# A change to a kernel

A Trainium2 kernel in Tile for eight cores. Each change is traced through the code before it is run; then its result is given, and at the end why.

## The inputs

From the reference program:

~~~python
kernel_name = 'mk_flamingo_gated_d1_seqx_r4_59b707'
~~~

The reference program's inputs, by name, type and shape, before any split over the cores:

~~~text
x: bfloat16 [4, 512, 256]
ctx_1024: bfloat16 [4, 512, 256]
g_xattn: bfloat16 [1]
g_ffn: bfloat16 [1]
L0_xattn_wq: bfloat16 [256, 256]
L0_xattn_bq: bfloat16 [256]
L0_xattn_wk: bfloat16 [256, 256]
L0_xattn_bk: bfloat16 [256]
L0_xattn_wv: bfloat16 [256, 256]
L0_xattn_bv: bfloat16 [256]
L0_ffn_Wq: bfloat16 [256, 256]
L0_ffn_Wk_c: bfloat16 [256, 64]
L0_ffn_Wv_c: bfloat16 [256, 64]
L0_ffn_Wk: bfloat16 [64, 256]
L0_ffn_Wv: bfloat16 [64, 256]
L0_ffn_Wo: bfloat16 [256, 256]
L0_ffn_W_shared_in: bfloat16 [256, 1024]
L0_ffn_W_shared_out: bfloat16 [512, 256]
L0_ffn_W1_shared: bfloat16 [256, 1024]
L0_ffn_W2_experts: bfloat16 [8, 512, 256]
L0_ffn_Wg_gate: bfloat16 [256, 2]
L0_ffn_We_gate: bfloat16 [256, 8]
L0_ffn_group_bias: bfloat16 [2]
L0_ffn_expert_bias: bfloat16 [8]
L0_ffn_norm1_w: bfloat16 [256]
L0_ffn_norm2_w: bfloat16 [256]
~~~

## The kernel

This version passes the check below.

~~~python
import numpy as np
import ml_dtypes
import concourse.bass as bass
import concourse.tile as tile
from concourse.masks import make_identity
from concourse import mybir
from concourse.libnrt import (
    PhysicalAddress,
    get_dma_mask_from_physical,
    logical_to_physical_core_id,
)
from concourse.kernels.custom_comms.operand import DstId, remote_transfer
F32 = mybir.dt.float32
F16 = mybir.dt.float16
BF = mybir.dt.bfloat16
AF = mybir.ActivationFunctionType
OP = mybir.AluOpType
AX = mybir.AxisListType
BATCH = ("core_a", "core_b")
def input_shard_spec():
    return {
        "x": (BATCH, "hbm", None),
        "ctx_1024": (BATCH, None, None),
    }
def _tables():
    ident = np.eye(128)
    mask = np.zeros((128, 4, 128), np.float32)
    for h in range(8):
        mask[h * 16:(h + 1) * 16, h % 4, :] = 1
    p = np.arange(128) % 16
    inv = 1.0 / 10000.0 ** (np.arange(0, 16, 2, dtype=np.float32) / 16)
    ang = np.arange(512, dtype=np.float32)[None, :] * inv[p // 2][:, None].astype(np.float32)
    rope = np.stack([np.cos(ang), np.sin(ang)], 1).reshape(128, 2, 2, 256)
    rope = np.ascontiguousarray(rope.transpose(2, 0, 1, 3)).astype(np.float32)
    return ident, mask, rope
def _engines(mask, n, skip=0):
    es = [e for e in range(16) if mask >> e & 1 and not skip >> e & 1][:n]
    assert len(es) == n
    return sum(1 << e for e in es)
SHIFT1 = 10.0
SHIFT2 = 40.0
SUM_MAX = 1e25
class Kern:
    def __init__(self, tc, ins, outs):
        self.tc, self.nc, self.ins, self.outs = tc, tc.nc, ins, outs
    def load(self):
        nc, ins, cp = self.nc, self.ins, self.cp
        _, mask, rope = _tables()
        t = lambda shape, dt, name: cp.tile(shape, dt, name=name)
        I = lambda k: ins["L0_xattn_" + k]
        Fn = lambda k: ins["L0_ffn_" + k]
        bc = lambda ap, n: ap[:].rearrange("(o n) -> o n", o=1).broadcast_to([128, n])
        rows = lambda ap: ap[:, :].rearrange("(c p) o -> p c o", p=128)
        self.x_bf = t([128, 2, 256], BF, "x_bf")
        nc.sync.dma_start(out=self.x_bf[:], in_=ins["x"][0].rearrange("(c p) d -> p c d", p=128))
        self.wnat = {k: t([128, 2, 256], BF, "n" + k) for k in ("wk", "wq", "wv")}
        nc.scalar.dma_start(out=self.wnat["wk"][:], in_=rows(I("wk")))
        nc.sync.dma_start(out=self.wnat["wq"][:], in_=rows(I("wq")))
        self.ctx = t([128, 4, 256], BF, "ctx")
        nc.sync.dma_start(out=self.ctx[:], in_=ins["ctx_1024"][0].rearrange("(c p) d -> p c d", p=128))
        self.bias = t([128, 3, 256], BF, "bias")
        nc.sync.dma_start(out=self.bias[:, 1, :], in_=bc(I("bk"), 256))
        nc.sync.dma_start(out=self.bias[:, 0, :], in_=bc(I("bq"), 256))
        self.mask = t([128, 4, 128], F16, "mask")
        nc.sync.dma_start(out=self.mask[:], in_=nc.inline_tensor(mask.astype(np.float16), name="hmask")[:])
        nc.sync.dma_start(out=self.wnat["wv"][:], in_=rows(I("wv")))
        nc.sync.dma_start(out=self.bias[:, 2, :], in_=bc(I("bv"), 256))
        self.warm = t([128, 1], F32, "warm")
        nc.vector.memset(self.warm[:], 0.0)
        nc.scalar.activation(self.warm[:], self.warm[:], AF.Exp)
        self.ident = t([128, 128], BF, "ident")
        make_identity(nc, self.ident[:])
        self.identh = t([128, 128], F16, "identh")
        nc.gpsimd.tensor_copy(self.identh[:], self.ident[:])
        self.eps = t([128, 1], F32, "eps")
        nc.vector.memset(self.eps[:], 1e-6)
        self.mhalf = t([128, 2], F32, "mhalf")
        nc.gpsimd.memset(self.mhalf[:], -0.5)
        self.avg = t([128, 1], BF, "avg")
        nc.vector.memset(self.avg[:], 1.0 / 128)
        self.idle = t([128, 512], BF, "idle")
        nc.vector.memset(self.idle[:], 0.0)
        self.keep_warm(6)
        self.one = t([128, 1], BF, "one")
        nc.vector.memset(self.one[:], 1.0)
        self.g = t([128, 2], BF, "g")
        self.tg = t([128, 2], F32, "tg")
    def load_late(self):
        nc, ins, cp = self.nc, self.ins, self.cp
        rope = _tables()[2]
        t = lambda shape, dt, name: cp.tile(shape, dt, name=name)
        Fn = lambda k: ins["L0_ffn_" + k]
        bc = lambda ap, n: ap[:].rearrange("(o n) -> o n", o=1).broadcast_to([128, n])
        rows = lambda ap: ap[:, :].rearrange("(c p) o -> p c o", p=128)
        self.Wc = t([128, 2, 128], BF, "Wc")
        nc.sync.dma_start(out=self.Wc[:, :, 0:64], in_=rows(Fn("Wk_c")))
        nc.sync.dma_start(out=self.Wc[:, :, 64:128], in_=rows(Fn("Wv_c")))
        self.Wkv = t([128, 256], BF, "Wkv")
        nc.sync.dma_start(out=self.Wkv[0:64, :], in_=Fn("Wk")[:, :])
        nc.sync.dma_start(out=self.Wkv[64:128, :], in_=Fn("Wv")[:, :])
        self.Wq = t([128, 2, 256], BF, "Wq")
        nc.sync.dma_start(out=self.Wq[:], in_=rows(Fn("Wq")))
        self.rope = t([128, 2, 256], F32, "rope")
        half = nc.sync.partition_id() % 2
        rt = nc.inline_tensor(rope, name="ropetab")
        nc.sync.dma_start(out=self.rope[:], in_=rt[bass.ds(half, 1)].rearrange("o p a t -> (o p) a t"))
        self.Wo = t([128, 2, 256], BF, "Wo")
        nc.sync.dma_start(out=self.Wo[:], in_=rows(Fn("Wo")))
        nc.gpsimd.dma_start(out=self.g[:, 0:1], in_=bc(ins["g_xattn"], 1))
        nc.gpsimd.dma_start(out=self.g[:, 1:2], in_=bc(ins["g_ffn"], 1))
        self.n1 = t([128, 256], BF, "n1")
        nc.gpsimd.dma_start(out=self.n1[:], in_=bc(Fn("norm1_w"), 256))
        self.n2 = t([128, 256], BF, "n2")
        nc.gpsimd.dma_start(out=self.n2[:], in_=bc(Fn("norm2_w"), 256))
        self.Wg = t([128, 2, 10], BF, "Wg")
        nc.gpsimd.dma_start(out=self.Wg[:, :, 0:2], in_=rows(Fn("Wg_gate")))
        nc.gpsimd.dma_start(out=self.Wg[:, :, 2:10], in_=rows(Fn("We_gate")))
        self.gb = t([128, 10], BF, "gb")
        nc.gpsimd.dma_start(out=self.gb[:, 0:2], in_=bc(Fn("group_bias"), 2))
        nc.gpsimd.dma_start(out=self.gb[:, 2:10], in_=bc(Fn("expert_bias"), 8))
        self.W1 = t([128, 2, 1024], BF, "W1")
        nc.sync.dma_start(out=self.W1[:], in_=rows(Fn("W1_shared")))
        self.Ws = t([128, 2, 1024], BF, "Ws")
        nc.sync.dma_start(out=self.Ws[:], in_=rows(Fn("W_shared_in")))
        self.Wso = t([128, 4, 256], BF, "Wso")
        nc.sync.dma_start(out=self.Wso[:], in_=rows(Fn("W_shared_out")))
        self.W2 = t([128, 8, 4, 256], BF, "W2")
        for j in range(4):
            nc.sync.dma_start(
                out=self.W2[:, 2 * j:2 * j + 2], in_=Fn("W2_experts")[2 * j:2 * j + 2].rearrange("e (c p) d -> p e c d", p=128))
    def evac(self, eng, dst, src, scale=1.0):
        nc = self.nc
        if eng == "act":
            nc.scalar.activation(dst, src, AF.Copy, scale=scale)
        elif scale == 1.0:
            nc.vector.tensor_copy(dst, src)
        else:
            nc.vector.tensor_scalar(dst, src, scale, None, op0=OP.mult)
    def wtile(self, shape, dt, name):
        return self.wp.tile(shape, dt, name=name, tag="w")
    def stile(self, shape, dt, name):
        return self.scp.tile(shape, dt, name=name, tag="s")
    def ftile(self, shape, dt, name):
        return self.fp.tile(shape, dt, name=name, tag="f")
    def otile(self, shape, dt, name):
        return self.op.tile(shape, dt, name=name, tag="o")
    def transpose2(self, dst, src, eng, ps=None):
        nc = self.nc
        if ps is None:
            ps = self.wtile([128, 2, 128], F16, "tps")
        for c in range(2):
            nc.tensor.transpose(ps[:, c, :], src[:, c * 128:(c + 1) * 128], self.identh[:])
        self.evac(eng, dst, ps[:])
    def qblocks(self, dst, qT, grp):
        src = qT.rearrange("p (o t) -> p o t", o=1).broadcast_to([128, 4, 128])
        self.nc.vector.tensor_tensor(dst[:, grp], src, self.mask[:], op=OP.mult)
    def keep_warm(self, n):
        ps = self.wtile([128, 512], F32, "warm_ps")
        for _ in range(n):
            self.nc.tensor.matmul(ps[:], lhsT=self.idle[:, 0:128], rhs=self.idle[:], start=True, stop=True)
    def S(self, i):
        nc = self.nc
        qblk, grp, kt, _, _, _, shift = self.steps[i]
        s = self.stile([128, 8, 128], F32, "s_ps")
        for a in range(2):
            r = slice(64 * a, 64 * a + 64)
            nc.tensor.matmul(s[:, 4 * a:4 * a + 4, :], lhsT=kt()[r], rhs=qblk()[r, grp, :, :], start=True, stop=True)
        p = self.pp.tile([128, 8, 128], BF, name="p_sb")
        self.exp = nc.scalar.activation(p[:], s[:], AF.Exp, bias=-shift).ins
        self.probs[i] = p
    def P(self, i):
        nc = self.nc
        _, grp, _, v, o_ps, first, _ = self.steps[i]
        p = self.probs.pop(i)
        for h in range(8):
            nc.tensor.matmul(o_ps()[:, grp * 8 + h, :], lhsT=p[:, h, :], rhs=v()[:, grp * 8 + h, :],
                             start=first and h == 0, stop=True, skip_group_check=True)
    def normalized(self, o, o_ps, grp, slot):
        nc = self.nc
        rc = self.rcs[:, slot, grp * 8:grp * 8 + 8].rearrange("p (h o) -> p h o", o=1)
        nc.vector.reciprocal(rc, o_ps[:, grp * 8:grp * 8 + 8, 16:17])
        nc.vector.tensor_tensor(o.rearrange("p (h e) -> p h e", h=8), o_ps[:, grp * 8:grp * 8 + 8, 0:16],
                                rc.broadcast_to([128, 8, 16]), op=OP.mult)
    def start(self):
        tc, nc = self.tc, self.nc
        t = lambda shape, dt, name: self.cp.tile(shape, dt, name=name)
        self.rcs = t([128, 4, 16], F32, "rcs")
        st = t([128, 2, 6], F32, "bst")
        mv = t([128, 2, 2], F32, "bmv")
        rs = t([128, 2], F32, "brs")
        for qt in range(2):
            nc.vector.bn_stats(st[:, qt, :], self.x_bf[:, qt, :])
        for qt in range(2):
            nc.vector.bn_aggr(mv[:, qt, :], st[:, qt, :])
        nc.vector.tensor_scalar(rs[:], mv[:, :, 1], 1e-5, None, op0=OP.add)
        self.pow0 = nc.gpsimd.tensor_tensor(rs[:], rs[:], self.mhalf[:], op=OP.pow).ins
        wT = {}
        wT["wk"] = self.wtrans("wk", self.wtile, "dve")
        wT["wq"] = self.wtrans("wq", self.wtile, "act")
        ctxT = [t([128, 2, 256], BF, "ctxT%d" % i) for i in range(2)]
        xn = [t([128, 256], F16, "xn%d" % i) for i in range(2)]
        xnT = [t([128, 2, 128], F16, "xnT%d" % i) for i in range(2)]
        def context(half):
            ps = self.stile([128, 2, 256], BF, "cps")
            for ic in range(2):
                for c in range(2):
                    nc.tensor.transpose(ps[:, ic, c * 128:(c + 1) * 128],
                                        self.ctx[:, 2 * half + c, ic * 128:(ic + 1) * 128], self.ident[:])
            self.evac("act", ctxT[half][:], ps[:])
        for qt in range(2):
            nc.vector.tensor_scalar(xn[qt][:], self.x_bf[:, qt, :], mv[:, qt, 0:1], rs[:, qt:qt + 1],
                                    op0=OP.subtract, op1=OP.mult)
        context(0)
        self.transpose2(xnT[0][:], xn[0][:], "dve", self.otile([128, 2, 128], F16, "xps"))
        bps = self.wtile([128, 4], F32, "bps")
        bcol = t([128, 4], F32, "bcol")
        for j in range(4):
            nc.tensor.matmul(bps[:, j:j + 1], lhsT=self.bias[:, j // 2, (j % 2) * 128:(j % 2 + 1) * 128], rhs=self.avg[:],
                             start=True, stop=True, skip_group_check=True)
        nc.vector.tensor_copy(bcol[:], bps[:])
        context(1)
        kT = [t([128, 512], F16, "kT%d" % g) for g in range(2)]
        qT = [[t([128, 128], F16, "qT%d%d" % (g, i)) for i in range(2)] for g in range(2)]
        self.qblk = [[t([128, 2, 4, 128], F16, "qblk%d%d" % (a, i)) for i in range(2)] for a in range(2)]
        self.kT1 = kT
        self.v1 = [t([128, 16, 17], BF, "v%d" % c) for c in range(4)]
        for c in range(4):
            nc.gpsimd.memset(self.v1[c][:, :, 16:17], 1.0)
        for qt in range(2):
            nc.gpsimd.memset(self.vv[qt][0][:, :, 16:17], 1.0)
        def queries(grp, qt):
            ps = self.wtile([128, 128], F32, "pq")
            for ic in range(2):
                nc.tensor.matmul(ps[:], lhsT=wT["wq"][:, ic, grp * 128:(grp + 1) * 128], rhs=xnT[qt][:, ic, :],
                                 start=(ic == 0), stop=(ic == 1))
            nc.vector.tensor_scalar(qT[grp][qt][:], ps[:], bcol[:, grp:grp + 1], 0.25, op0=OP.add, op1=OP.mult)
            self.qblocks(self.qblk[0][qt], qT[grp][qt][:], grp)
        def keys(grp, half, eng):
            ps = self.wtile([128, 256], F32, "pk")
            for ic in range(2):
                nc.tensor.matmul(ps[:], lhsT=wT["wk"][:, ic, grp * 128:(grp + 1) * 128], rhs=ctxT[half][:, ic, :],
                                 start=(ic == 0), stop=(ic == 1))
            dst, b = kT[grp][:, half * 256:(half + 1) * 256], bcol[:, 2 + grp:3 + grp]
            if eng == "act":
                nc.scalar.activation(dst, ps[:], AF.Identity, bias=b)
            else:
                nc.vector.tensor_scalar(dst, ps[:], b, None, op0=OP.add)
        def values(c):
            ps = self.wtile([128, 256], F32, "pv")
            for ic in range(2):
                nc.tensor.matmul(ps[:], lhsT=ctxT[c // 2][:, ic, (c % 2) * 128:(c % 2 + 1) * 128], rhs=wT["wv"][:, ic, :],
                                 start=(ic == 0), stop=(ic == 1))
            nc.vector.tensor_tensor(self.v1[c][:, :, 0:16], ps[:].rearrange("p (h e) -> p h e", h=16),
                                    self.bias[:, 2, :].rearrange("p (h e) -> p h e", h=16), op=OP.add)
        queries(0, 0)
        keys(0, 0, "act")
        keys(0, 1, "dve")
        self.S(0)
        self.S(1)
        queries(1, 0)
        self.S(2)
        keys(1, 0, "dve")
        keys(1, 1, "dve")
        wT["wv"] = self.wtrans("wv", self.otile, "dve")
        self.S(3)
        values(0)
        values(1)
        self.P(0)
        self.S(4)
        values(2)
        values(3)
        self.P(1)
        self.S(5)
        self.P(2)
        self.P(3)
        self.transpose2(xnT[1][:], xn[1][:], "dve")
        queries(0, 1)
        queries(1, 1)
    def wtrans(self, k, pool, eng):
        nc = self.nc
        ps = pool([128, 2, 256], BF, "wps")
        for oc in range(2):
            for ic in range(2):
                nc.tensor.transpose(ps[:, ic, oc * 128:(oc + 1) * 128],
                                    self.wnat[k][:, oc, ic * 128:(ic + 1) * 128], self.ident[:])
        w = self.cp.tile([128, 2, 256], BF, name="T" + k)
        self.evac(eng, w[:], ps[:])
        return w
    def compose(self):
        nc = self.nc
        with self.tc.issue_after(self.exp):
            nc.scalar.activation(self.tg[:], self.g[:], AF.Tanh)
        t = lambda shape, dt, name: self.cp.tile(shape, dt, name=name)
        pair = lambda ap: ap.rearrange("p (a two) -> p a two", two=2)
        ps = self.wtile([128, 2, 128], BF, "pwc")
        for ic in range(2):
            nc.tensor.transpose(ps[:, ic, :], self.Wc[:, ic, :], self.ident[:])
        WcT = t([128, 2, 128], BF, "WcT")
        nc.vector.tensor_copy(WcT[:], ps[:])
        yield
        self.Wkr = t([128, 2, 2, 256], F16, "Wkr")
        self.Wvf = t([128, 2, 256], F16, "Wvf")
        for ic in range(2):
            ps = self.wtile([128, 256], F32, "pwk")
            nc.tensor.matmul(ps[:], lhsT=WcT[0:64, ic, :], rhs=self.Wkv[0:64, :], start=True, stop=True)
            nc.vector.tensor_copy(self.Wkr[:, ic, 0, :], ps[:])
            d, s = pair(self.Wkr[:, ic, 1, :]), pair(self.Wkr[:, ic, 0, :])
            nc.gpsimd.tensor_scalar(d[:, :, 0], s[:, :, 1], -1.0, None, op0=OP.mult)
            nc.gpsimd.tensor_copy(d[:, :, 1], s[:, :, 0])
            ps = self.wtile([128, 256], F32, "pwv")
            nc.tensor.matmul(ps[:], lhsT=WcT[64:128, ic, :], rhs=self.Wkv[64:128, :], start=True, stop=True)
            nc.vector.tensor_copy(self.Wvf[:, ic, :], ps[:])
            yield
        self.Wqr = t([128, 2, 2, 256], BF, "Wqr")
        with self.tc.issue_after(self.pow0):
            for ic in range(2):
                nc.gpsimd.tensor_scalar(self.Wqr[:, ic, 0, :], self.Wq[:, ic, :], 0.25, None, op0=OP.mult)
                d, s = pair(self.Wqr[:, ic, 1, :]), pair(self.Wqr[:, ic, 0, :])
                nc.gpsimd.tensor_scalar(d[:, :, 0], s[:, :, 1], -1.0, None, op0=OP.mult)
                nc.gpsimd.tensor_copy(d[:, :, 1], s[:, :, 0])
            self.n2g = t([128, 256], F32, "n2g")
            nc.gpsimd.tensor_scalar(self.n2g[:], self.n2[:], self.tg[:, 1:2], None, op0=OP.mult)
    def middle(self, qt, exchange=True):
        nc, sp = self.nc, self.sp
        ev = "act" if qt else "dve"
        x1 = self.x1[qt]
        st = sp.tile([128, 2, 6], F32, name="cst")
        o = sp.tile([128, 256], F32, name="o_sb")
        for grp in range(2):
            gs = slice(grp * 128, (grp + 1) * 128)
            self.normalized(o[:, gs], self.o1[qt], grp, qt)
            nc.vector.scalar_tensor_tensor(x1[:, gs], o[:, gs], self.tg[:, 0:1], self.x_bf[:, qt, gs], op0=OP.mult, op1=OP.add)
            nc.vector.bn_stats(st[:, grp, :], x1[:, gs])
            if grp == 0:
                yield
        mv = sp.tile([128, 2], F32, name="cmv")
        nc.vector.bn_aggr(mv[:], st[:])
        rs = sp.tile([128, 1], F32, name="crs")
        nc.vector.tensor_scalar(rs[:], mv[:, 1:2], 1e-5, None, op0=OP.add)
        nc.gpsimd.tensor_tensor(rs[:], rs[:], self.mhalf[:, 0:1], op=OP.pow)
        srch = sp.tile([128, 256], F16, name="srch")
        nc.vector.tensor_scalar(srch[:], x1[:], mv[:, 0:1], rs[:], op0=OP.subtract, op1=OP.mult)
        yield
        srcT = sp.tile([128, 2, 128], F16, name="srcT")
        self.transpose2(srcT[:], srch[:], "dve")
        yield
        rt = self.rope[:, :, qt * 128:(qt + 1) * 128]
        kown, vown = self.kk[qt][0], self.vv[qt][0]
        for grp in range(2):
            self.rotated(kown[:, grp, :], self.Wkr, srcT, rt, grp)
        ps = self.wtile([128, 256], F32, "pv2")
        for ic in range(2):
            nc.tensor.matmul(ps[:], lhsT=srcT[:, ic, :], rhs=self.Wvf[:, ic, :], start=(ic == 0), stop=(ic == 1))
        self.evac(ev, vown[:, :, 0:16], ps[:].rearrange("p (h e) -> p h e", h=16))
        if exchange:
            self.send([qt], self.cc.sems[qt])
        yield
        q2T = sp.tile([128, 2, 128], F16, name="q2T")
        for grp in range(2):
            self.rotated(q2T[:, grp, :], self.Wqr, srcT, rt, grp)
            self.qblocks(self.qblk[1][qt], q2T[:, grp, :], grp)
        nc.gpsimd.tensor_scalar(self.src[qt][:], x1[:], mv[:, 0:1], rs[:], op0=OP.subtract, op1=OP.mult)
    def rotated(self, dst, w, srcT, rt, grp):
        nc = self.nc
        ps = self.wtile([128, 2, 128], F32, "prot")
        for a in range(2):
            for ic in range(2):
                nc.tensor.matmul(ps[:, a, :], lhsT=w[:, ic, a, grp * 128:(grp + 1) * 128], rhs=srcT[:, ic, :],
                                 start=(ic == 0), stop=(ic == 1), skip_group_check=True)
        m = self.sp.tile([128, 2, 128], F16, name="rot")
        nc.vector.tensor_tensor(m[:], ps[:], rt, op=OP.mult)
        nc.vector.tensor_tensor(dst, m[:, 0, :], m[:, 1, :], op=OP.add)
    def arms(self):
        for arm in self.tc.SwitchCoreId([mybir.EngineType.Pool], n=256):
            par = arm.node_id_4 & 1
            phys = [logical_to_physical_core_id(arm.logical - arm.logical % 8 + r, par, trn_type="TRN2") for r in range(8)]
            yield arm, phys, arm.logical % 8
    def send(self, qts, sem):
        cc = self.cc
        for arm, phys, me in self.arms():
            pa = PhysicalAddress.from_phys(phys[me ^ 1])
            mask = get_dma_mask_from_physical(phys[me], phys[me ^ 1])
            to = [DstId(rid=arm.pa.rid, pnc=pa.pnc)]
            m1 = _engines(mask, 8)
            m2 = _engines(mask, 8, m1)
            for qt in qts:
                (kown, koth), (vown, voth) = self.kk[qt], self.vv[qt]
                cc.remote_dma_fused([
                    remote_transfer(dst_ids=to, dma_engine_mask=m1, remote_sem=sem.sem, src=kown[:], dst=koth[:]),
                    remote_transfer(dst_ids=to, dma_engine_mask=m2, remote_sem=sem.sem, src=vown[:], dst=voth[:]),
                ])
        cc.wait_inc(sem, 16 * len(qts), acquire=[a for qt in qts for a in (self.kk[qt][1][:], self.vv[qt][1][:])])
    def rms_scale(self, u, name, eng):
        nc, sp = self.nc, self.sp
        junk = sp.tile([128, 256], BF, name="junk")
        ss = sp.tile([128, 1], F32, name="ss" + name)
        if eng == "act":
            nc.scalar.activation(junk[:], u, AF.Square, scale=1.0 / 16, accum_out=ss[:])
        else:
            nc.vector.scalar_tensor_tensor(junk[:], u, 1.0 / 256, u, op0=OP.mult, op1=OP.mult, accum_out=ss[:])
        rs = sp.tile([128, 1], F32, name="rr" + name)
        nc.vector.tensor_scalar(rs[:], ss[:], 1e-6, None, op0=OP.add)
        nc.gpsimd.tensor_tensor(rs[:], rs[:], self.mhalf[:, 0:1], op=OP.pow)
        return rs
    def hidden(self, w, fT, name, qt):
        nc = self.nc
        tile = self.wtile if self.fp is None else self.ftile
        ps = [tile([128, 4, 128], F32, name + "ab"[a]) for a in range(2)]
        for a in range(2):
            for c in range(4):
                for ic in range(2):
                    nc.tensor.matmul(ps[a][:, c, :], lhsT=w[:, ic, a * 512 + c * 128:a * 512 + (c + 1) * 128],
                                     rhs=fT[:, ic, :], start=(ic == 0), stop=(ic == 1), skip_group_check=True)
        return ps
    def swiglu(self, ps, name, pool):
        nc, sp = self.nc, self.sp
        th = sp.tile([128, 4, 128], F32, name="th")
        self.tanh = nc.scalar.activation(th[:], ps[0][:, :, :], AF.Tanh, scale=0.5).ins
        h = sp.tile([128, 4, 128], BF, name="hT" + name)
        u = sp.tile([128, 4, 128], F32, name="su")
        nc.vector.scalar_tensor_tensor(u[:], th[:], 1.0, ps[0][:, :, :], op0=OP.add, op1=OP.mult)
        if pool:
            bb = sp.tile([128, 4, 128], F32, name="bb")
            nc.scalar.activation(bb[:], ps[1][:, :, :], AF.Copy, scale=0.5)
            nc.gpsimd.tensor_tensor(h[:], u[:], bb[:], op=OP.mult)
        else:
            nc.vector.scalar_tensor_tensor(h[:], u[:], 0.5, ps[1][:, :, :], op0=OP.mult, op1=OP.mult)
        return h
    def gates(self, fT, tile):
        nc, sp = self.nc, self.sp
        ps = tile([128, 10], F32, "pg")
        for ic in range(2):
            nc.tensor.matmul(ps[:], lhsT=fT[:, ic, :], rhs=self.Wg[:, ic, :], start=(ic == 0), stop=(ic == 1))
        lg = sp.tile([128, 10], F32, name="lg")
        nc.vector.tensor_tensor(lg[:], ps[:], self.gb[:], op=OP.add)
        yield
        ng = sp.tile([128, 1], F32, name="ng")
        nc.vector.tensor_reduce(ng[:], lg[:, 0:2], axis=AX.X, op=OP.max, negate=True)
        pen = sp.tile([128, 2], F32, name="pen")
        nc.vector.tensor_scalar(pen[:, 0:1], lg[:, 0:1], lg[:, 1:2], -1e30, op0=OP.is_lt, op1=OP.mult)
        nc.vector.tensor_scalar(pen[:, 1:2], lg[:, 0:1], lg[:, 1:2], -1e30, op0=OP.is_ge, op1=OP.mult)
        eg = sp.tile([128, 2], F32, name="eg")
        sg = sp.tile([128, 1], F32, name="sg")
        nc.scalar.activation(eg[:], lg[:, 0:2], AF.Exp, bias=ng[:], accum_out=sg[:])
        le = sp.tile([128, 2, 4], F32, name="le")
        nc.vector.tensor_tensor(le[:], lg[:, 2:10].rearrange("p (a b) -> p a b", a=2),
                                pen[:].rearrange("p (a o) -> p a o", o=1).broadcast_to([128, 2, 4]), op=OP.add)
        lef = le[:].rearrange("p a b -> p (a b)")
        yield
        m8 = sp.tile([128, 8], F32, name="m8")
        nc.vector.max(m8[:], lef)
        yield
        ne = sp.tile([128, 1], F32, name="ne")
        nc.vector.tensor_scalar(ne[:], m8[:, 0:1], -1.0, None, op0=OP.mult)
        nc.vector.memset(m8[:, 2:8], 3e38)
        ee = sp.tile([128, 8], F32, name="ee")
        se = sp.tile([128, 1], F32, name="se")
        nc.scalar.activation(ee[:], lef, AF.Exp, bias=ne[:], accum_out=se[:])
        rep = sp.tile([128, 8], F32, name="rep")
        nc.vector.match_replace(out=rep[:], in_to_replace=m8[:], in_values=lef, imm_value=3.3e38)
        yield
        den = sp.tile([128, 1], F32, name="den")
        nc.vector.tensor_tensor(den[:], sg[:], se[:], op=OP.mult)
        nc.vector.reciprocal(den[:], den[:])
        keep = sp.tile([128, 8], F32, name="keep")
        nc.vector.scalar_tensor_tensor(keep[:], rep[:], 3.2e38, ee[:], op0=OP.is_ge, op1=OP.mult)
        yield
        w = sp.tile([128, 8], F32, name="wexp")
        nc.vector.tensor_scalar(w[:], keep[:], den[:], None, op0=OP.mult)
        self.wexp = w
    def ffn(self, qt):
        nc, sp = self.nc, self.sp
        ev = "act" if qt else "dve"
        tile = self.wtile
        sa = sp.tile([128, 256], F16, name="sa")
        for grp in range(2):
            self.normalized(sa[:, grp * 128:(grp + 1) * 128], self.o2[qt], grp, 2 + qt)
            yield
        saT = sp.tile([128, 2, 128], F16, name="saT")
        self.transpose2(saT[:], sa[:], ev, tile([128, 2, 128], F16, "tps"))
        yield
        ps = tile([128, 256], F32, "po")
        for ic in range(2):
            nc.tensor.matmul(ps[:], lhsT=saT[:, ic, :], rhs=self.Wo[:, ic, :], start=(ic == 0), stop=(ic == 1))
        u = sp.tile([128, 256], F32, name="u1")
        nc.vector.tensor_tensor(u[:], ps[:], self.src[qt][:], op=OP.add)
        yield
        rs = self.rms_scale(u[:], "a", ev)
        f = sp.tile([128, 256], F16, name="f16")
        nc.vector.scalar_tensor_tensor(f[:], u[:], rs[:], self.n1[:], op0=OP.mult, op1=OP.mult)
        fT = sp.tile([128, 2, 128], F16, name="fT")
        self.transpose2(fT[:], f[:], ev, tile([128, 2, 128], F16, "tps"))
        yield
        for _ in self.gates(fT, tile):
            pass
        w = self.wexp
        h = self.swiglu(self.hidden(self.W1, fT, "h1", qt), "r", False)
        yield
        sh = self.swiglu(self.hidden(self.Ws, fT, "h2", qt), "s", True)
        if qt == 1:
            dm = sp.tile([128, 1], F32, name="dm")
            with self.tc.issue_after(self.tanh):
                nc.scalar.activation(dm[:], self.eps[:], AF.Sqrt)
        yield
        ps = (self.otile if qt else self.wtile)([128, 256], F32, "psh")
        nc.tensor.matmul(ps[:], lhsT=self.identh[:], rhs=f[:], start=True, stop=False)
        acc = sp.tile([128, 256], F32, name="acc")
        first = True
        for b in range(4):
            ep = self.ftile([128, 2, 256], F32, "pe")[:, :, :]
            for c in range(4):
                nc.tensor.matmul(ep, lhsT=h[:, c, :], rhs=self.W2[:, 2 * b:2 * b + 2, c, :], start=(c == 0), stop=(c == 3))
            ys = []
            for j in range(2):
                e = 2 * b + j
                if b % 2 == 0:
                    y = sp.tile([128, 256], F16, name="ye%d" % j)
                    nc.scalar.activation(y[:], ep[:, j, :], AF.Copy, scale=w[:, e:e + 1])
                    ys.append(y)
                elif first:
                    first = False
                    nc.vector.tensor_scalar(acc[:], ep[:, j, :], w[:, e:e + 1], None, op0=OP.mult)
                else:
                    nc.vector.scalar_tensor_tensor(acc[:], ep[:, j, :], w[:, e:e + 1], acc[:], op0=OP.mult, op1=OP.add)
            if b % 2 == 0:
                held = ys
            else:
                for y in held:
                    nc.tensor.matmul(ps[:], lhsT=self.identh[:], rhs=y[:], start=False, stop=False)
            yield
        for c in range(4):
            nc.tensor.matmul(ps[:], lhsT=sh[:, c, :], rhs=self.Wso[:, c, :], start=False, stop=(c == 3))
        nc.vector.tensor_tensor(acc[:], ps[:], acc[:], op=OP.add)
        if qt == 0:
            rs = self.rms_scale(acc[:], "b", "dve")
        else:
            ss = sp.tile([128, 1], F32, name="ssb1")
            junk = sp.tile([128, 256], BF, name="junk")
            nc.scalar.activation(junk[:], acc[:], AF.Square, scale=1.0 / 16, accum_out=ss[:])
            sq = sp.tile([128, 1], F32, name="sqb")
            nc.scalar.activation(sq[:], ss[:], AF.Sqrt, bias=self.eps[:])
            rs = sp.tile([128, 1], F32, name="rsb")
            nc.vector.reciprocal(rs[:], sq[:])
        z = sp.tile([128, 256], F32, name="z")
        nc.vector.tensor_tensor(z[:], acc[:], self.n2g[:], op=OP.mult)
        yield
        nc.vector.scalar_tensor_tensor(self.yout[qt][:], z[:], rs[:], self.x1[qt][:], op0=OP.mult, op1=OP.add)
    def gather(self, sems, every, eng):
        tc, nc, cc = self.tc, self.nc, self.cc
        for arm, phys, me in self.arms():
            pa = PhysicalAddress.from_phys(phys[0])
            mask = _engines(get_dma_mask_from_physical(phys[me], phys[0]), 8)
            for qt in range(2):
                cc.remote_dma(every[qt][:, me], self.yout[qt][:], remote_sem=sems[qt], pid=pa.pnc,
                              routing_id=arm.pa.rid, dma_engine_mask=mask)
            if me == 0:
                for qt in range(2):
                    cc.wait_inc(sems[qt], 64, acquire=[every[qt][:]])
        out = self.outs[0][:, :, :].rearrange("a b d -> (a b d)").rearrange("(r c p d) -> c p r d", r=8, c=2, p=128)
        with tc.If(nc.partition_id() == 0):
            for qt in range(2):
                eng.dma_start(out=out[qt], in_=every[qt][:])
    def check_sums(self):
        nc, cc = self.nc, self.cc
        t = lambda shape, dt, name: self.cp.tile(shape, dt, name=name)
        rcs = self.rcs[:].rearrange("p a b -> p (a b)")
        ok = t([128, 64], F32, "ok")
        nc.vector.tensor_scalar(ok[:], rcs, 1.0 / SUM_MAX, None, op0=OP.is_ge)
        both = t([128, 64], F32, "okboth")
        cnt = t([128, 1], F32, "okcnt")
        nc.vector.scalar_tensor_tensor(both[:], rcs, SUM_MAX, ok[:], op0=OP.is_le, op1=OP.mult, accum_out=cnt[:])
        cntb = t([128, 1], BF, "okcntb")
        nc.vector.tensor_copy(cntb[:], cnt[:])
        ps = self.wtile([1, 1], F32, "okps")
        nc.tensor.matmul(ps[:], lhsT=cntb[:], rhs=self.one[:], start=True, stop=True)
        mine = t([1, 16], F32, "okmine")
        nc.vector.tensor_copy(mine[:], ps[:].broadcast_to([1, 16]))
        cc.remote_dma_broadcast_einops(self.okall[:], mine[:], remote_sem=cc.sems[4], repeat="R p f -> S p R f")
    def redo_if_unsafe(self):
        nc, tc, cc = self.nc, self.tc, self.cc
        t = lambda shape, dt, name: self.cp.tile(shape, dt, name=name)
        cc.wait_inc(cc.sems[4], 16, acquire=[self.okall[:]])
        tot = t([1, 1], F32, "oktot")
        nc.vector.tensor_reduce(tot[:], self.okall[:, :, 0], axis=AX.X, op=OP.add)
        bad = t([1, 1], mybir.dt.int32, "bad")
        nc.vector.tensor_scalar(bad[:], tot[:], 8 * 128 * 64 - 0.5, None, op0=OP.is_lt)
        rv = nc.values_load(bad[0:1, 0:1], min_val=0, max_val=1)
        with tc.If(rv > 0):
            self.redo()
    def attend_exact(self, qblk, kts, vts):
        nc, sp = self.nc, self.sp
        o_ps = self.otile([128, 16, 17], F32, "o_ps")
        for h in range(16):
            s = self.ftile([128, 512], F32, "sx")
            for j, kt in enumerate(kts):
                r = slice(h % 8 // 4 * 64, h % 8 // 4 * 64 + 64)
                nc.tensor.matmul(s[:, j * 128:(j + 1) * 128], lhsT=qblk[r, h // 8, h % 4, :],
                                 rhs=kt[h // 8][r], start=(j == 0), stop=(j == 3), skip_group_check=True)
            mx = sp.tile([128, 1], F32, name="mx")
            nc.vector.tensor_reduce(mx[:], s[:], axis=AX.X, op=OP.max, negate=True)
            p = sp.tile([128, 512], BF, name="px")
            nc.scalar.activation(p[:], s[:], AF.Exp, bias=mx[:])
            pt = self.wtile([128, 4, 128], BF, "ptx")
            for j in range(4):
                nc.tensor.transpose(pt[:, j, :], p[:, j * 128:(j + 1) * 128], self.ident[:])
            ptb = sp.tile([128, 4, 128], BF, name="ptx_sb")
            nc.vector.tensor_copy(ptb[:], pt[:])
            for j in range(4):
                nc.tensor.matmul(o_ps[:, h, :], lhsT=ptb[:, j, :], rhs=vts[j][:, h, :],
                                 start=(j == 0), stop=(j == 3), skip_group_check=True)
        return o_ps
    def redo(self):
        cc = self.cc
        chunk = lambda g, c: self.kT1[g][:, c * 128:(c + 1) * 128]
        for qt in range(2):
            self.o1[qt] = self.attend_exact(self.qblk[0][qt], [[chunk(g, c) for g in range(2)] for c in range(4)], self.v1)
            for _ in self.middle(qt, False):
                pass
        self.send([0, 1], cc.sems[5])
        kts = [[self.kk[q][o][:, g, :] for g in range(2)] for o in range(2) for q in range(2)]
        vts = [self.vv[q][o] for o in range(2) for q in range(2)]
        for qt in range(2):
            self.o2[qt] = self.attend_exact(self.qblk[1][qt], kts, vts)
            for _ in self.ffn(qt):
                pass
        self.gather([cc.sems[6], cc.sems[7]], self.every[2:4], self.nc.gpsimd)
    def run(self):
        nc = self.nc
        t = lambda shape, dt, name: self.cp.tile(shape, dt, name=name)
        self.x1 = [t([128, 256], F32, "x1_%d" % i) for i in range(2)]
        self.src = [t([128, 256], F32, "src%d" % i) for i in range(2)]
        self.o1, self.o2, self.probs, self.steps = {}, {}, {}, []
        def acc(store, qt):
            def get():
                if qt not in store:
                    store[qt] = self.otile([128, 16, 17], F32, "o_ps")
                return store[qt]
            return get
        for qt in range(2):
            for grp in range(2):
                for c in range(4):
                    self.steps.append((lambda qt=qt: self.qblk[0][qt], grp,
                                       lambda grp=grp, c=c: self.kT1[grp][:, c * 128:(c + 1) * 128],
                                       lambda c=c: self.v1[c], acc(self.o1, qt), grp == 0 and c == 0, SHIFT1))
        for qt in range(2):
            for kq in range(2):
                for oth in range(2):
                    for grp in range(2):
                        self.steps.append((lambda qt=qt: self.qblk[1][qt], grp,
                                           lambda kq=kq, oth=oth, grp=grp: self.kk[kq][oth][:, grp, :],
                                           lambda kq=kq, oth=oth: self.vv[kq][oth], acc(self.o2, qt),
                                           (kq, oth, grp) == (0, 0, 0), SHIFT2))
        self.spool = self.tc.psum_pool(name="sps", bufs=2)
        self.scp = self.spool.__enter__()
        E = mybir.EngineType
        S, P = self.S, self.P
        with self.tc.manual_schedule(engines={E.Activation, E.DVE, E.PE, E.Pool, E.SP}):
            self.load()
            self.start()
            self.load_late()
        with self.tc.manual_schedule(engines={E.PE}):
            m = [self.middle(0), self.middle(1)]
            comp = self.compose()
            f = [self.ffn(0), self.ffn(1)]
            def go(g, n=1):
                for _ in range(n):
                    next(g, None)
            at = {6: [comp], 7: [comp], 8: [comp], 9: [comp], 11: [m[0]], 12: [m[0]], 13: [m[0]]}
            for i in range(6, 18):
                S(i)
                if i not in (9, 17):
                    P(i - 2)
                if i in (8, 16):
                    P(i - 1)
                    go(m[i // 16])
                if i in at:
                    go(at[i][0])
                if i in (6, 14):
                    go(m[i // 14])
            S(18)
            P(16)
            S(19)
            P(17)
            P(18)
            self.keep_warm(2)
            go(m[1])
            P(19)
            go(m[1], 2)
            for i in range(20, 32):
                S(i)
                if i >= 22 and i != 25:
                    P(i - 2)
                if i == 24:
                    go(f[0])
                    P(23)
                    go(f[0])
                if i in (25, 26, 29, 30, 31):
                    go(f[0])
            P(30)
            go(f[1])
            P(31)
            go(f[1])
            self.spool.__exit__(None, None, None)
            with self.tc.psum_pool(name="fps", bufs=4) as self.fp:
                for k, n in [(0, 1), (1, 1), (0, 1), (1, 1), (0, 2), (1, 3), (0, 9), (1, 20)]:
                    go(f[k], n)
                    if k == 1 and n == 3:
                        self.check_sums()
                self.gather(self.cc.sems[2:4], self.every[0:2], nc.sync)
        with self.tc.psum_pool(name="xps", bufs=4) as self.fp:
            self.redo_if_unsafe()
def kernel(tc, ins, outs):
    nc = tc.nc
    k = Kern(tc, ins, outs)
    with (
        tc.sbuf_pool(name="const", bufs=1) as k.cp,
        tc.sbuf_pool(name="work", bufs=2) as k.sp,
        tc.sbuf_pool(name="probs", bufs=4) as k.pp,
        tc.psum_pool(name="wps", bufs=3) as k.wp,
        tc.psum_pool(name="ops", bufs=1) as k.op,
    ):
        k.fp = None
        t = lambda shape, dt, name: k.cp.tile(shape, dt, name=name)
        k.kk = [[t([128, 2, 128], F16, "k%d%d" % (i, a)) for a in range(2)] for i in range(2)]
        k.vv = [[t([128, 16, 17], BF, "vv%d%d" % (i, a)) for a in range(2)] for i in range(2)]
        k.every = [t([128, 8, 256], BF, "every%d" % i) for i in range(4)]
        k.yout = [t([128, 256], BF, "yout%d" % i) for i in range(2)]
        k.okall = t([1, 8, 16], F32, "okall")
        shared = [k.okall[:], *[a[:] for a in k.every], *[k.kk[i][1][:] for i in range(2)], *[k.vv[i][1][:] for i in range(2)]]
        with tc.collective(replica_groups=[list(range(8))], shared_outs=shared, sems=8) as k.cc:
            k.run()
~~~

## The check

Each version is built for the chip and then run in the instruction-level simulator with its race detector on. The run must end, and the outputs must be finite and agree with the reference within bounds. A version can fail by a data race, a semaphore race, a deadlock, NaN or inf, wrong values, a read of memory that it has not written, or a refusal by the build. The simulator fills memory that was never written with NaN and refuses most reads of bytes that still belong to an earlier tile. Tile gives a tile its slot at its first write; tiles of one tag take their slots in the order in which the code first writes them, while other ready work may be reordered; a deadlock over slots is found when the kernel is built.

## Change 1, to the kernel above

~~~diff
--- before.py
+++ after.py
@@ -173,13 +173,13 @@
         _, grp, _, v, o_ps, first, _ = self.steps[i]
         p = self.probs.pop(i)
         for h in range(8):
-            nc.tensor.matmul(o_ps()[:, grp * 8 + h, :], lhsT=p[:, h, :], rhs=v()[:, grp * 8 + h, :],
+            nc.tensor.matmul(o_ps()[:, h, :], lhsT=p[:, h, :], rhs=v()[:, grp * 8 + h, :],
                              start=first and h == 0, stop=True, skip_group_check=True)
     def normalized(self, o, o_ps, grp, slot):
         nc = self.nc
         rc = self.rcs[:, slot, grp * 8:grp * 8 + 8].rearrange("p (h o) -> p h o", o=1)
-        nc.vector.reciprocal(rc, o_ps[:, grp * 8:grp * 8 + 8, 16:17])
-        nc.vector.tensor_tensor(o.rearrange("p (h e) -> p h e", h=8), o_ps[:, grp * 8:grp * 8 + 8, 0:16],
+        nc.vector.reciprocal(rc, o_ps[:, :, 16:17])
+        nc.vector.tensor_tensor(o.rearrange("p (h e) -> p h e", h=8), o_ps[:, :, 0:16],
                                 rc.broadcast_to([128, 8, 16]), op=OP.mult)
     def start(self):
         tc, nc = self.tc, self.nc
@@ -258,21 +258,19 @@
         self.S(0)
         self.S(1)
         queries(1, 0)
-        self.S(2)
+        wT["wv"] = self.wtrans("wv", self.otile, "dve")
         keys(1, 0, "dve")
         keys(1, 1, "dve")
-        wT["wv"] = self.wtrans("wv", self.otile, "dve")
-        self.S(3)
+        self.S(2)
         values(0)
         values(1)
         self.P(0)
-        self.S(4)
+        self.S(3)
         values(2)
         values(3)
         self.P(1)
-        self.S(5)
+        self.S(4)
         self.P(2)
-        self.P(3)
         self.transpose2(xnT[1][:], xn[1][:], "dve")
         queries(0, 1)
         queries(1, 1)
@@ -328,7 +326,7 @@
         o = sp.tile([128, 256], F32, name="o_sb")
         for grp in range(2):
             gs = slice(grp * 128, (grp + 1) * 128)
-            self.normalized(o[:, gs], self.o1[qt], grp, qt)
+            self.normalized(o[:, gs], self.o1[qt, grp], grp, qt)
             nc.vector.scalar_tensor_tensor(x1[:, gs], o[:, gs], self.tg[:, 0:1], self.x_bf[:, qt, gs], op0=OP.mult, op1=OP.add)
             nc.vector.bn_stats(st[:, grp, :], x1[:, gs])
             if grp == 0:
@@ -474,7 +472,7 @@
         tile = self.wtile
         sa = sp.tile([128, 256], F16, name="sa")
         for grp in range(2):
-            self.normalized(sa[:, grp * 128:(grp + 1) * 128], self.o2[qt], grp, 2 + qt)
+            self.normalized(sa[:, grp * 128:(grp + 1) * 128], self.o2[qt, grp], grp, 2 + qt)
             yield
         saT = sp.tile([128, 2, 128], F16, name="saT")
         self.transpose2(saT[:], sa[:], ev, tile([128, 2, 128], F16, "tps"))
@@ -589,7 +587,7 @@
             self.redo()
     def attend_exact(self, qblk, kts, vts):
         nc, sp = self.nc, self.sp
-        o_ps = self.otile([128, 16, 17], F32, "o_ps")
+        o_ps = [self.otile([128, 8, 17], F32, "o_ps") for _ in range(2)]
         for h in range(16):
             s = self.ftile([128, 512], F32, "sx")
             for j, kt in enumerate(kts):
@@ -606,21 +604,21 @@
             ptb = sp.tile([128, 4, 128], BF, name="ptx_sb")
             nc.vector.tensor_copy(ptb[:], pt[:])
             for j in range(4):
-                nc.tensor.matmul(o_ps[:, h, :], lhsT=ptb[:, j, :], rhs=vts[j][:, h, :],
+                nc.tensor.matmul(o_ps[h // 8][:, h % 8, :], lhsT=ptb[:, j, :], rhs=vts[j][:, h, :],
                                  start=(j == 0), stop=(j == 3), skip_group_check=True)
         return o_ps
     def redo(self):
         cc = self.cc
         chunk = lambda g, c: self.kT1[g][:, c * 128:(c + 1) * 128]
         for qt in range(2):
-            self.o1[qt] = self.attend_exact(self.qblk[0][qt], [[chunk(g, c) for g in range(2)] for c in range(4)], self.v1)
+            self.o1[qt, 0], self.o1[qt, 1] = self.attend_exact(self.qblk[0][qt], [[chunk(g, c) for g in range(2)] for c in range(4)], self.v1)
             for _ in self.middle(qt, False):
                 pass
         self.send([0, 1], cc.sems[5])
         kts = [[self.kk[q][o][:, g, :] for g in range(2)] for o in range(2) for q in range(2)]
         vts = [self.vv[q][o] for o in range(2) for q in range(2)]
         for qt in range(2):
-            self.o2[qt] = self.attend_exact(self.qblk[1][qt], kts, vts)
+            self.o2[qt, 0], self.o2[qt, 1] = self.attend_exact(self.qblk[1][qt], kts, vts)
             for _ in self.ffn(qt):
                 pass
         self.gather([cc.sems[6], cc.sems[7]], self.every[2:4], self.nc.gpsimd)
@@ -630,26 +628,26 @@
         self.x1 = [t([128, 256], F32, "x1_%d" % i) for i in range(2)]
         self.src = [t([128, 256], F32, "src%d" % i) for i in range(2)]
         self.o1, self.o2, self.probs, self.steps = {}, {}, {}, []
-        def acc(store, qt):
+        def acc(store, *key):
             def get():
-                if qt not in store:
-                    store[qt] = self.otile([128, 16, 17], F32, "o_ps")
-                return store[qt]
+                if key not in store:
+                    store[key] = self.otile([128, 8, 17], F32, "o_ps")
+                return store[key]
             return get
         for qt in range(2):
             for grp in range(2):
                 for c in range(4):
                     self.steps.append((lambda qt=qt: self.qblk[0][qt], grp,
                                        lambda grp=grp, c=c: self.kT1[grp][:, c * 128:(c + 1) * 128],
-                                       lambda c=c: self.v1[c], acc(self.o1, qt), grp == 0 and c == 0, SHIFT1))
+                                       lambda c=c: self.v1[c], acc(self.o1, qt, grp), c == 0, SHIFT1))
+        order = [[(kq, oth, grp) for kq in range(2) for oth in range(2) for grp in range(2)],
+                 [(kq, oth, grp) for grp in range(2) for kq in range(2) for oth in range(2)]]
         for qt in range(2):
-            for kq in range(2):
-                for oth in range(2):
-                    for grp in range(2):
-                        self.steps.append((lambda qt=qt: self.qblk[1][qt], grp,
-                                           lambda kq=kq, oth=oth, grp=grp: self.kk[kq][oth][:, grp, :],
-                                           lambda kq=kq, oth=oth: self.vv[kq][oth], acc(self.o2, qt),
-                                           (kq, oth, grp) == (0, 0, 0), SHIFT2))
+            for kq, oth, grp in order[qt]:
+                self.steps.append((lambda qt=qt: self.qblk[1][qt], grp,
+                                   lambda kq=kq, oth=oth, grp=grp: self.kk[kq][oth][:, grp, :],
+                                   lambda kq=kq, oth=oth: self.vv[kq][oth], acc(self.o2, qt, grp),
+                                   (kq, oth) == (0, 0), SHIFT2))
         self.spool = self.tc.psum_pool(name="sps", bufs=2)
         self.scp = self.spool.__enter__()
         E = mybir.EngineType
@@ -665,47 +663,31 @@
             def go(g, n=1):
                 for _ in range(n):
                     next(g, None)
-            at = {6: [comp], 7: [comp], 8: [comp], 9: [comp], 11: [m[0]], 12: [m[0]], 13: [m[0]]}
-            for i in range(6, 18):
+            extras = {
+                5: [(comp, 1), (m[0], 1)], 6: [(comp, 1)], 7: [(comp, 1)], 8: [(comp, 1)],
+                9: [(m[0], 1)], 12: [(m[0], 1)], 13: [(m[0], 1), (m[1], 1)], 14: [(m[0], 1)],
+                17: [(m[1], 1)], 19: [(None, 2), (m[1], 3)],
+                24: [(f[0], 1)], 25: [(f[0], 1)], 26: [(f[0], 1)], 27: [(f[0], 1)], 29: [(f[0], 1), (f[1], 1)],
+                30: [(f[0], 1)], 31: [(f[0], 1)],
+            }
+            for i in range(5, 32):
                 S(i)
-                if i not in (9, 17):
+                if i != 20:
                     P(i - 2)
-                if i in (8, 16):
-                    P(i - 1)
-                    go(m[i // 16])
-                if i in at:
-                    go(at[i][0])
-                if i in (6, 14):
-                    go(m[i // 14])
-            S(18)
-            P(16)
-            S(19)
-            P(17)
-            P(18)
-            self.keep_warm(2)
-            go(m[1])
-            P(19)
-            go(m[1], 2)
-            for i in range(20, 32):
-                S(i)
-                if i >= 22 and i != 25:
-                    P(i - 2)
-                if i == 24:
-                    go(f[0])
-                    P(23)
-                    go(f[0])
-                if i in (25, 26, 29, 30, 31):
-                    go(f[0])
+                if i == 19:
+                    P(18)
+                for g, n in extras.get(i, []):
+                    if g is None:
+                        self.keep_warm(n)
+                    else:
+                        go(g, n)
             P(30)
-            go(f[1])
             P(31)
-            go(f[1])
             self.spool.__exit__(None, None, None)
             with self.tc.psum_pool(name="fps", bufs=4) as self.fp:
-                for k, n in [(0, 1), (1, 1), (0, 1), (1, 1), (0, 2), (1, 3), (0, 9), (1, 20)]:
+                for k, n in [(1, 1), (0, 1), (1, 1), (0, 1), (1, 1), (0, 2), (1, 2), (0, 1), (1, 1), (0, 1), (1, 20)]:
                     go(f[k], n)
-                    if k == 1 and n == 3:
-                        self.check_sums()
+                self.check_sums()
                 self.gather(self.cc.sems[2:4], self.every[0:2], nc.sync)
         with self.tc.psum_pool(name="xps", bufs=4) as self.fp:
             self.redo_if_unsafe()
@@ -716,8 +698,8 @@
         tc.sbuf_pool(name="const", bufs=1) as k.cp,
         tc.sbuf_pool(name="work", bufs=2) as k.sp,
         tc.sbuf_pool(name="probs", bufs=4) as k.pp,
-        tc.psum_pool(name="wps", bufs=3) as k.wp,
-        tc.psum_pool(name="ops", bufs=1) as k.op,
+        tc.psum_pool(name="wps", bufs=2) as k.wp,
+        tc.psum_pool(name="ops", bufs=2) as k.op,
     ):
         k.fp = None
         t = lambda shape, dt, name: k.cp.tile(shape, dt, name=name)
~~~

### Trace

1. The hunks, in order.
   - `P` writes `o_ps()[:, h, :]`, and `normalized` reads `o_ps[:, :, ...]`.
   - `start` moves `wtrans("wv")` ahead of `keys(1, *)`, shifts S/P, and drops `S(5)` and `P(3)`.
   - `middle` and `ffn` read `self.o1[qt, grp]` and `self.o2[qt, grp]`.
   - `attend_exact` makes two `[128, 8, 17]` otiles, and `redo` unpacks them.
   - `acc` keys on `(qt, grp)`; the first flags and the qt=1 step order change.
   - The main loop becomes `extras` over 5..31, the fps list changes, and `check_sums` moves to the end.
   - Pool `wps` goes from 3 to 2 and `ops` from 1 to 2.

2. PSUM space. `s_ps` `[128,8,128]` F32 is 4 KiB, two banks; two buffers take 4 banks. With `wps` 2 and `ops` 2 the total is 8. After `spool.__exit__`, `fps` takes 4 one-bank buffers: 8 again, and the same for `xps`. An `o_ps` of 8*17*4 = 544 B fits one bank. The sum is exact and legal.

3. Accumulation bits. `start=first and h == 0` clears the bank's bits at h=0; heads 1..7 find clear bits and overwrite, and later steps add. The Trainium skill's PSUM page gives this idiom for disjoint columns. Each tile now has its own bank, so each needs its own first. Stage one uses `c == 0`: steps 0, 4, 8, 12, one per (qt, grp). Stage two uses `(kq, oth) == (0, 0)`: steps 16 and 17 for qt 0, 24 and 28 for qt 1. Each is the earliest P of its tile, so stale data is never added.

4. Is every P issued once, after its S? `start` issues S0..S4 and P0..P2. The loop at i=5 gives S5, P3; at i=18 S18, P16; at i=19 S19, P17, P18; i=20 skips P; i=21 gives P19; i=31 gives P29; then P30 and P31. There is no gap and no double `pop`. Live probs at S(i) are i-2, i-1 and i, three of four buffers; in `start`, S3 follows P0. No hang on "probs".

5. Start order. S2 needs only `kT[0]` and `qblk[0][0]` group 0. S4 needs group 1: `queries(1, 0)` and `keys(1, *)` precede it. P0 and P1 follow `values(0)` and `values(1)`; P2 and P3 follow `values(2)` and `values(3)`. S8 needs `queries(0,1)`, written at the end of `start`. Every w tile here has its reader traced directly after its writer, so two slots suffice even with all five engines in program order.

6. The o tag, first-write order: xps, wv wps, o1(0,0), o1(0,1), o1(1,0), o1(1,1), o2(0,0), o2(0,1), o2(1,0), o2(1,1), psh of qt 1. With two slots, could PE in program order wait for a reader that needs later PE work?
   - xps and wps are evacuated in `start` before P0.
   - o1(0,1) starts at P4 (i=6), in the slot wps left.
   - o1(1,0) starts at P8 (i=10); o1(0,0) is read by m[0] at i=5, after P3.
   - o1(1,1) starts at P12 (i=14); o1(0,1) is read at i=9, after P7.
   - o2(0,0) starts at P16 (i=18); o1(1,0) is read by m[1] at i=13, after P11.
   - o2(0,1) starts at P17 (i=19); o1(1,1) is read at i=17, after P15.
   - o2(1,0) starts at P24 (i=26); o2(0,0) is read by f[0] at i=24, after P22 = (1,1,0), the last group-0 step.
   - o2(1,1) starts at P28 (i=30); o2(0,1) is read at i=25, after P23.
   - psh starts after both o2(1,*) reads: at i=29 after P27, and in the first fps entry after P31.
   
   Each release is traced before the claim, so there is no cycle. The same table shows no normalization reads an unfinished sum, and every key exists in the dict by then.

7. Generator counts. `compose` has three yields and gets four gos, i=5..8; `tg` is written in the first, ahead of m[0] at i=5. m[0] gets gos at 5, 9, 12, 13, 14, and m[1] at 13, 17 and three at 19: five each, which is a full `middle`. `Wkr` and `Wqr` are complete at i=8, before m[0]'s fourth go. `qblk[1][0]` is written at i=14, before S16; own `kk[1][0]` and `qblk[1][1]` at i=19, before S20 and S24. The sends are at 13 and 19, before S18 and S22 read the received tiles. All cores follow the same order, so no core waits for a send stuck behind its own wait.

8. f[0] gets 24, 25, 26, 27, 29, 30, 31: seven gos, to the yield after `h2`. So its `ftile` use starts only once `fps` is open. The fps list gives f[0] 1+1+2+1+1 = 6 more, gos 8..13, through the final `yout`. f[1] has one go, then 1+1+1+2+1+20, so it finishes too. f[1]'s `hidden` runs at go 6, with `fp` set.

9. Can the w tag deadlock with two slots? f[0]'s `hidden` through wtile has a and b both traced before `swiglu` reads them. In go 6, `pg` is read by `lg` first; h1a and h1b then hold both slots until `swiglu` reads them, and no other w tile falls between. h2a and h2b follow likewise. f[0]'s `psh` opens at go 8 and closes at go 12. Between, f[1] makes tps, po, tps and pg, each read before the next. One slot rotates while `psh` keeps the other. Would strict rotation demand psh's slot? The passing version already put four w tiles inside psh's life with three slots, which strict rotation could not have served; the scheduler takes any free slot. This closes.

10. Work tiles with two buffers. f[1]'s `wexp` and `hTr` arrive at its go 6 while f[0]'s are still held: two live, two slots. `ye0`/`ye1` of f[1] come after f[0]'s are consumed. `acc` and `z` are one per qt. `self.tanh` at f[1]'s go 7 is its own, so `dm` adds no backward edge. `self.exp` at i=5 is S5's, already traced.

11. `check_sums` last: all eight (slot, grp) parts of `rcs`, 64 columns, are written, by `normalized` with slots 0..3, before it reads. Its broadcast precedes `gather` and the wait on `sems[4]` in trace order; the increments are unchanged.

12. `redo`: across the 16 heads the two otiles have two slots. `middle` or `ffn` releases them before the next pair. `ptx` is one w tile at a time. The keys match, and `[h // 8][:, h % 8, :]` is in range.

13. Weighing: no fault found. The riskiest change is two w slots with `psh` held through f[1]'s early part, closed by step 9's one-at-a-time readers; next is the o-tag rotation, closed by i=24 ahead of P24. The forecast is a pass.

Verdict before the run: it passes the check (chance of passing: 84 in 100).

### Result

The version passed the check.

## Why change 1 passed

A near version read memory that it had not written, or went out of bounds:

~~~text
concourse.bass_interp.WorkerFailure: Worker process crashed during simulation: 1 (exit code 1), 2 (exit code 1), 3 (exit code 1), 4 (exit code 1), 5 (exit code 1), 6 (exit code 1), 7 (exit code 1), 8 (exit code 1)
Worker 1 raised RuntimeError: Attempt to read data for sbuf tensor tg_180 (id: 41) accessed memory that's uninitialized
(The other workers' errors are in this exception's `raised`, and on stderr.)
~~~

From that version to this one:

~~~diff
--- before.py
+++ after.py
@@ -665,5 +665,5 @@
                     next(g, None)
             extras = {
-                5: [(m[0], 1), (comp, 1)], 6: [(comp, 1)], 7: [(comp, 1)], 8: [(comp, 1)],
+                5: [(comp, 1), (m[0], 1)], 6: [(comp, 1)], 7: [(comp, 1)], 8: [(comp, 1)],
                 9: [(m[0], 1)], 12: [(m[0], 1)], 13: [(m[0], 1), (m[1], 1)], 14: [(m[0], 1)],
                 17: [(m[1], 1)], 19: [(None, 2), (m[1], 3)],
~~~

The easiest place to break is the generator order after `P(3)` at i=5. The first go of `middle(0)` runs group 0 up to its first yield, and there `nc.vector.scalar_tensor_tensor(x1[:, gs], o[:, gs], self.tg[:, 0:1], ...)` reads `tg`. In the printed code the only write of `tg` is `nc.scalar.activation(self.tg[:], self.g[:], AF.Tanh)`, the first instruction of `compose`, reached only at that generator's first go.

This version lists `5: [(comp, 1), (m[0], 1)]`. The Tanh is therefore traced first, and the read depends on it.

The near version differs only in listing `(m[0], 1)` ahead of `(comp, 1)`. Its read is traced when `tg` has no earlier writer, so there is no write for it to depend on, and the run stopped with `sbuf tensor tg_180 ... accessed memory that's uninitialized`. The message names the tensor but not the reading instruction; this read is the only one of `tg` traced before the Tanh, since the `n2g` read comes at i=8, group 1's at i=9, those of `middle(1)` at i=13 and i=17, and those of `redo` after the loop.

The passing kernel was protected alike: at i=6 `go(at[i][0])`, which is `comp`, stands before `go(m[i // 14])`.

The deciding rule is that a read's producer must be traced before it, since dependencies are built from tile access history. The same i=5 go comes after `P(3)`, so the `o1[0, 0]` sum it reads is complete.

On a chip. No chip run of this version is shown, and a pass in the simulator leaves that open.

The trace in hindsight. Step 7 decided it: "`tg` is written in the first, ahead of m[0] at i=5" is the very order the near version reversed.

Step 9, "already put four w tiles inside psh's life", is false: the passing kernel put five there, tps, po, tps, pg and `okps`, since `check_sums` ran before `(0, 9)`. The inference from it survives. Its "takes any free slot" was a guess about the builder; the build's success settles that this layout has no slot deadlock.

Step 10, "while f[0]'s are still held", is false for `wexp` and `hTr`: f[0] last reads both at its go 11, in `(0, 2)`, traced before f[1]'s go 6 in `(1, 2)`.

Step 4's "Live probs at S(i) are i-2, i-1 and i" does not hold at i=20: `P(18)` already ran at i=19, so only 19 and 20 are live there. The bound of four buffers is unaffected.

The pass also settles the o-slot rotation of step 6.

To carry over. When a change reorders the steps of interleaved generators, check for every tile that one generator writes and another reads, here `tg`, that the writer's go is traced before the reader's, including the order within a single list entry.
